# A change to a kernel

A Trainium2 kernel in raw Bass. Each change is traced through the code before it is run; then its result is given, and at the end why.

## The inputs

From the reference program:

~~~python
kernel_name = 'mk_gnn_preln_d2_gnn_r8_53ac95'
~~~

The reference program's inputs, by name, type and shape:

~~~text
x: float32 [6250, 256]
src: int32 [206250]
dst: int32 [206250]
edge_attr_64: float32 [206250, 64]
L0_gnn_W1: float32 [320, 512]
L0_gnn_b1: float32 [512]
L0_gnn_W2: float32 [512, 256]
L0_gnn_b2: float32 [256]
L1_gnn_w_neigh: float32 [256, 256]
L1_gnn_w_self: float32 [256, 256]
L1_gnn_b_self: float32 [256]
~~~

## The kernel

This version passes the check below. Parts that the changes do not touch are left out, as marked.

~~~python
from contextlib import ExitStack
import numpy as np
import concourse.bass as bass
from concourse import mybir
from concourse.alu_op_type import AluOpType as ALU
ACT = mybir.ActivationFunctionType
AX = mybir.AxisListType
F32 = mybir.dt.float32
F16 = mybir.dt.float16
BF16 = mybir.dt.bfloat16
I32 = mybir.dt.int32
U32 = mybir.dt.uint32
P = 128
def gnn_kernel(nc, x, src, dst, edges, w1, b1, w2, b2, wneighT, wselfT, bself, out):
    N, D = x.shape
# ... lines 16 to 19 left out
    CH = 8
    GE = CH * P
    G = -(-E // GE)
# ... lines 23 to 26 left out
    T = 2 * (-(-N // (2 * P)))
    NP = T * P
    TF = N // P
    REST = N - TF * P
    TN = TF + 1
    U = T // 2
    WIN = 48
    NW = -(-N // WIN)
    SLOTS = 6
    PARTS = 3
    FULL = G // SLOTS
    TAIL = G - FULL * SLOTS
    LAG = PARTS - 1
    H0 = 2, 2 + U
    XL = 8
    XPARTS = TF // XL
    SPAN = 4
    READY = 15
    AHEAD = 2
    EVEN = 64
    BODIES = (FULL - H0[0]) // SPAN
    REMAIN = G - (H0[0] + BODIES * SPAN) * SLOTS
    BESIDE = BODIES
    NEED = -(-4 * P // (SPAN * SLOTS))
    LIMIT = NEED, 4 * P - NEED * (SLOTS * H0[0] + READY - LAG)
    NM = 2 * P
    SL = P
    CB = NP // 2 // P
    CT = P // 2
    KEYS = 2 * TN
    SC = 8
    ST = CT // SC
    BC = SC // 2
    KB = 5
# ... lines 61 to 67 stand in the diff
    GC = 9
    GR = 2 * (P // GW) * GC
    WS = P // GW
# ... lines 71 to 79 stand in the diff
        for c in range(GC):
            quad_step.append(max(fetch_step[(g * GC + c + 1) * WS - 1] + LANDED, free))
        finish.append(quad_step[-1] // ST + 1)
    order = []
    for t in range(1, DT + 1):
        order.append(t - 1)
        order += [DT + g for g in range(GT) if finish[g] == t]
    place = {t: m for m, t in enumerate(order)}
    KEY0 = U // 2 - NK
    NOKEY = 1024.0
    SCALE = 2048.0
# ... lines 91 to 97 stand in the diff
        def sb(name, shape, dt):
            return ctx.enter_context(nc.sbuf_tensor(name, shape, dt))
        def sem(name):
            return ctx.enter_context(nc.semaphore(name))
        def sems(name, n=2):
            return [sem(f"{name}{q}") for q in range(n)]
        table = nc.dram_tensor("h1_table", (NP, 2 * D), F16).ap()
        xr = sb("xr", [P, T, D], F32)
        hreg = sb("hreg", [P, T, D], F32)
        h0T = hreg[:, :, :].rearrange("p t (h n) -> p t h n", h=DH)
        htab = hreg[:, :, :].rearrange("p t d -> p (t d)").bitcast(F16).rearrange("p (t d) -> p t d", t=T)
        sumT = hreg[:, :, :].rearrange("p t d -> p (t d)").rearrange("p (h n) -> p h n", h=DH)
        areg = sb("areg", [P, NP], F32)
        acc = areg
        unreached = areg[:, P * TN:P * T]
        adj = areg[:, :].bitcast(BF16)[:, 0:2 * P * TN].rearrange("p (q n h) -> p q n h", q=2, n=P)
        rs1 = sb("rs1", [P, T], F32)
        nm1 = sb("nm1", [P, T], F32)
        cntN = sb("cntN", [P, T], F32)
        invT = sb("invT", [P, T], F32)
        wide = sb("wide", [P, 5 * HID + 2 * GB * SL + max(G * CH, RING * WS * D - 5 * HID - 2 * GB * SL, 2 * KB * SL)], F32)
        relT = wide[:, 5 * HID + 2 * GB * SL:5 * HID + 2 * GB * SL + G * CH].rearrange("p (g c) -> p g c", c=CH)
        base = sb("base", [1, G], I32)
        flag = sb("flag", [1, 2], I32)
        kreg = sb("kreg", [P, 2, DB, SL], I32)
        pairs16 = kreg[:, :, :, :].rearrange("p k b s -> p (k b s)").bitcast(F16).rearrange(
            "p (k j d) -> p k j d", k=2, d=2)
        w1a = wide[:, 0:HID]
        w1b = wide[:, HID:3 * HID].rearrange("p (h n) -> p h n", h=DH)
        w2s = wide[:, 3 * HID:5 * HID].rearrange("p (h n) -> p h n", h=HB)
        gidx = wide[:, 5 * HID:5 * HID + 2 * GB * SL].bitcast(I32).rearrange("p (k b s) -> p k b s", k=2, b=GB)
        gidxf = wide[:, 5 * HID:5 * HID + 2 * GB * SL].rearrange("p (k b s) -> p k b s", k=2, b=GB)
        near = wide[:, 0:RING * WS * D].bitcast(F16).rearrange("p (r w d) -> p r w d", r=RING, d=2 * D)
        wns = sb("wns", [P, DH, D], F32)
        wss = sb("wss", [P, DH, D], F32)
        b1T = sb("b1T", [P, HB], F32)
        b2bc = sb("b2bc", [P, D], F32)
        bsbc = sb("bsbc", [P, D], F32)
        ident = sb("ident", [P, P], F32)
        ident16 = sb("ident16", [P, P], F16)
        ones = sb("ones", [P, P], F32)
        iota = sb("iota", [P, WIN], F32)
# ... lines 140 to 145 stand in the diff
        gchunki = sb("gchunki", [GR, 1], I32)
        gnode0 = sb("gnode0", [GR, GB], F32)
        gstart = sb("gstart", [GR, GB], U32)
        gshift = sb("gshift", [GR, GB], F32)
        oreg = sb("oreg", [P, 2, BW], F32)
        more = sb("more", [P, 2, BW], F16)
        hbuf = sb("hbuf", [P, 2, 2, D], F32)
        hids = sb("hids", [P, 2, HB, NM], F32)
        deg = sb("deg", [FE, NM], F32)
        h0buf = sb("h0buf", [P, 2, D], F32)
        aggn = sb("aggn", [P, 2, NM], F32)
        st6 = sb("st6", [P, 2, 2, 6], F32)
        mv = sb("mv", [P, 2, 2, 2], F32)
        ve = sb("ve", [P, 2, 2], F32)
        sd = sb("sd", [P, 2, 2], F32)
        rsq = sb("rsq", [P, 2, 2], F32)
        nmq = sb("nmq", [P, 2, 2], F32)
        epst = sb("epst", [P, 1], F32)
        ln0 = sb("ln0", [P, 6, T], F32)
        viol = sb("viol", [P, 11], F32)
        limit = sb("limit", [P, 2], F32)
        noplace = sb("noplace", [P, NK + 1], F32)
        wstart = sb("wstart", [P, 1], F32)
        relw = sb("relw", [P, CH], F32)
        tot = sb("tot", [T, 1], F32)
        totb = sb("totb", [T, CB], F32)
        startu = sb("startu", [P, DB], U32)
        key, away = oreg[:, 0, 0:KB * SL], oreg[:, 1, 0:KB * SL]
        wspace = wide[:, 5 * HID + 2 * GB * SL:]
        khi = wspace[:, 0:KB * SL].bitcast(I32)
        key16 = [wspace[:, KB * SL:2 * KB * SL].bitcast(F16)[:, 0:KB * SL], more[:, 0, 0:KB * SL]]
        lo16 = [wspace[:, KB * SL:2 * KB * SL].bitcast(F16)[:, KB * SL:2 * KB * SL], more[:, 1, 0:KB * SL]]
# ... lines 178 to 180 left out
        onekey = [h[:, SC * P:SC * (P + KEYS)].rearrange("p (c k) -> p c k", c=SC) for h in h16]
# ... lines 182 to 187 left out
        onenear = neigh16[:, 0:RING * WS * GW].rearrange("p (r w n) -> p r w n", r=RING, n=GW)
        nearkey = neigh16[:, BW:BW + GB * GR]
        nearsrc = aggn[:, :, :].rearrange("p q n -> p (q n)").bitcast(U32)[:, 0:GB * GR]
# ... lines 191 to 196 left out
        ones_top = ones[:, :].bitcast(BF16).rearrange("p (n d) -> p n d", d=2)[:, 0:FE, 1]
# ... lines 198 to 213 left out
        bank = [cpl[0][:, 0, :], cpl[0][:, 1, :], cpl[1][:, 0, :], cpl[1][:, 1, :]]
# ... lines 215 to 245 left out
        s_startp = sem("s_startp")
# ... lines 247 to 271 left out
        s_dense = sem("s_dense")
# ... lines 273 to 285 left out
        s_out = sems("s_out_", 3)
# ... lines 287 to 321 left out
        def nodes_of(part):
            return part * XL, (part + 1) * XL if part < XPARTS - 1 else T
# ... lines 324 to 343 left out
        def mask_repeated(pool, v):
            return pool.affine_select(out=v, in_=v, compare_op=ALU.is_ge, fill=-NOKEY * 8, base=-REPEATED,
                                      pattern=[[1, CH]] + [[0, 2]] * (len(v.shape) - 2), channel_multiplier=CH)
# ... lines 347 to 352 left out
        def _(sp):
# ... lines 354 to 389 left out
                        load_slots((SPAN - 1) * (part - AHEAD) + i + 1)
                    load_x(part)
                loop(sp, load_slots, (SPAN - 1) * (XPARTS - AHEAD) + 1, FULL)
                for q in range(TAIL - 1):
                    load(FULL, q)
                load(FULL, TAIL - 1, last_edge_rows)
            with sp.Else():
                for part in range(AHEAD, XPARTS):
                    load_x(part)
                def load_any(g, rows_of=None):
                    sp.wait_ge(a_group, g)
                    sp.dma_start(edg[:, 0, :, :].rearrange("p c f -> p (c f)"),
                                 edge_rows(g) if rows_of is None else rows_of).then_inc(a_edges, 16)
                loop(sp, load_any, 1, GF)
                load_any(GF, last_edge_rows)
            def store_h1(i, q):
                u = 2 * i + q
                sp.wait_ge(s_tab[q], i + 1)
                sp.dma_start(table[bass.ds(2 * u * P, 2 * P), :].rearrange("(t p) d -> p t d", p=P),
                             htab[:, bass.ds(2 * u, 2), :]).then_inc(n_table, 16)
            def store_two(i):
                store_h1(i, 0)
                store_h1(i, 1)
            loop(sp, store_two, 0, U // 2)
            store_h1(U // 2, 0)
            with sp.If(in_places(sp)):
                def result(t, m, q, n=P):
                    sp.wait_ge(s_res, m + 1)
# ... lines 418 to 424 stand in the diff
                sp.wait_ge(s_adj, ST)
                load_index_table(sp, raw1i[:, 0], n_raw, dst)
                load_index_table(sp, raw1i[:, 1], n_raw, src)
                def any_result(t, n=P):
                    sp.wait_ge(n_res, t + 1)
                    sp.dma_start(out[bass.ds(t * P, n), :], hbuf[0:n, 0, 0, :]).then_inc(n_out, 16)
                loop(sp, any_result, 0, TF)
                any_result(TF, REST)
                sp.wait_ge(n_out, 16 * TN)
        @block.gpsimd
        def _(pool):
            pool.memset(xr[:, TF:T, :], 0.0).then_inc(s_zero, 1)
            pool.memset(viol[:, :], 0.0)
            pool.memset(epst[:, :], EPS)
            pool.memset(ident[:, :], 0.0)
# ... lines 440 to 445 stand in the diff
                      allow_small_or_imprecise_dtypes=True)
            pool.iota(limit[:, :], pattern=[[LIMIT[0] * P, 2]], base=LIMIT[1], channel_multiplier=LIMIT[0],
                      allow_small_or_imprecise_dtypes=True)
            pool.iota(node0[:, :], pattern=[[2 * P, DB]], base=0, channel_multiplier=2,
# ... lines 450 to 456 stand in the diff
                               base=0, pattern=[[-1, P]], channel_multiplier=1)
            pool.drain()
            pool.tensor_copy(ident16[:, :], ident[:, :])
            for k in range(2):
                pool.affine_select(out=below[:, k, :], in_=below[:, k, :], compare_op=ALU.is_ge, fill=1.0,
                                   base=k * P, pattern=[[-2, P]], channel_multiplier=1)
                pool.affine_select(out=below_windows[:, k, :].rearrange("p (t c w) -> p t c w", t=2, c=GC),
# ... lines 464 to 469 stand in the diff
            pool.wait_ge(s_idx_act, CH)
            mask_repeated(pool, relP[:, GF, :, :]).then_inc(s_masked, 1)
            def add_b2(u):
                pool.wait_ge(s_h0, 2 * u + 2)
                v = xr[:, bass.ds(2 * u, 2), :]
                pool.tensor_tensor(v, v, b2bc[:, :].unsqueeze(1).broadcast_to([P, 2, D]), ALU.add).then_inc(s_b2, 1)
            with pool.If(in_windows(pool)):
                pool.wait_ge(s_w, 9 * 16)
                loop(pool, add_b2, 0, U)
            with pool.Else():
                pool.wait_ge(a_trc, CH)
                mask_repeated(pool, dstT0[:, GF, :]).then_inc(s_masked, 1)
                pool.wait_ge(s_w, 9 * 16)
                loop(pool, add_b2, 0, U)
            pool.wait_ge(s_start, 1)
            for b in range(DB):
                for k, v in enumerate((dst, src)):
                    pool.indirect_dma_start(kreg[:, k, b, :], None, v.rearrange("(e a) -> e a", a=1),
                                            bass.IndirectOffsetOnAxis(ap=startu[:, b:b + 1], axis=0)).then_inc(s_places, 16)
                if b % KB in PAUSES:
                    pool.wait_ge(s_places, 16 * 2 * (b + 1))
            for b in range(GB):
                for k, v in enumerate((dst, src)):
                    pool.indirect_dma_start(gidx[0:GR, k, b, :], None, v.rearrange("(e a) -> e a", a=1),
                                            bass.IndirectOffsetOnAxis(ap=gstart[:, b:b + 1], axis=0)).then_inc(s_near, 16)
            with pool.If(in_places(pool)):
                pool.wait_ge(n_table, 16 * U)
                pool.wait_ge(s_nearsrc, 1)
                for k in range(GT * GC * WS):
                    n, w = k // WS, k % WS
                    if w == 0 and n >= RING:
                        pool.wait_ge(s_burst, n - RING + 1)
                    pool.wait_ge(s_cplp, ST + 1 + fetch_step[k])
# ... lines 503 to 505 left out
            with pool.Else():
                pool.wait_ge(n_trc, 2 * CH)
                mask_repeated(pool, dstT1[:, GF, :]).then_inc(s_masked, 2)
                def any_group(n):
                    pool.wait_ge(n_table, 16 * U)
# ... lines 511 to 516 left out
        def _(act):
# ... lines 518 to 580 left out
            with act.If(in_windows(act)):
                def span(k):
                    begun, due = k >= 1, k >= 2
                    us = [u for u in range(SPAN * k, SPAN * (k + 1)) if u < U]
# ... lines 585 to 618 left out
            with act.Else():
# ... lines 620 to 630 left out
                loop(act, both_h0, 1, U)
# ... lines 632 to 643 left out
            def copy_keys(n):
                act.wait_ge(s_keytr, n + 1)
                act.activation(pairs16[:, 0, bass.ds(n * KB * P, KB * P), :],
                               bank16[:, 0:KB * P].unsqueeze(2).broadcast_to([P, KB * P, 2]), ACT.Copy).then_inc(s_keyT, 1)
            def copy_places(n):
                act.wait_ge(s_lotr, n + 1)
                act.activation(pairs16[:, 1, bass.ds(n * KB * P, KB * P), :],
                               bank16[:, 0:KB * P].unsqueeze(2).broadcast_to([P, KB * P, 2]), ACT.Copy).then_inc(s_loT, 1)
# ... lines 652 to 671 left out
            for n in range(NK - 1):
                layer0(KEY0 + n, n)
            hidden(U // 2 - 1, 0, own=1)
            hidden(U // 2 - 1, 1, own=1)
            copy_keys(NK - 1)
            for q in range(2):
                sd_of(U // 2 - 1, q)
            copy_places(NK - 1)
            hidden(U // 2, 0, own=2)
            hidden(U // 2, 1, own=2)
            def copy_counts(t, par, s):
                act.wait_ge(s_cplp, t * ST + s + 1)
                step = adj[:, par, :, :].rearrange("p n h -> p (n h)")[:, s * SC * KEYS:(s + 1) * SC * KEYS]
                act.activation(step.rearrange("p (a k) -> p a k", a=2),
                               cpl[s % 2][:, :, 0:BC * KEYS], ACT.Copy).then_inc(s_adj, 1)
# ... lines 687 to 696 left out
            for s in range(ST):
                if s < 2:
                    h1(U // 2 - 1, s)
                if s == 4:
                    sd_of(U // 2, 0)
                    h1(U // 2, 0)
                copy_counts(0, 0, s)
            act.wait_ge(s_tab[0], U // 2 + 1)
            act.wait_ge(s_tab[1], U // 2)
            with act.If(in_places(act)):
                for t in range(DT):
                    if t < DT - 1 and t > 0:
                        act.wait_ge(s_dense, t)
                    ends = [g for g in range(GT) if finish[g] == t]
                    for s in range(ST):
                        if t < DT - 1:
                            copy_counts(t + 1, (t + 1) % 2, s)
                        if t > 0 and s == 1:
                            h1_tile(t - 1, place[t - 1])
                        if t > 0 and s == 3:
                            copy_transposed(place[t - 1])
                        for g in ends:
                            if s == 4:
                                h1_tile(DT + g, place[DT + g])
                            if s == 5:
                                copy_transposed(place[DT + g])
                h1_tile(DT - 1, place[DT - 1])
                copy_transposed(place[DT - 1])
            with act.Else():
# ... lines 726 to 739 left out
                loop(act, self_part, 1, TN)
# ... lines 741 to 753 left out
                loop(act, copy_sums, 1, TN)
        @block.tensor
        def _(pe):
# ... lines 757 to 832 left out
            def complete_counts():
                pe.wait_ge(s_h0T, U)
# ... lines 835 to 886 left out
            with pe.Else():
# ... lines 888 to 894 left out
                loop(pe, h0tr, 1, U)
# ... lines 896 to 899 left out
                        else:
                            pe.wait_ge(s_edges[0], 16)
                        pe.wait_ge(a_oneh, g * NW + w + 1)
                        edge_sums(bank[0], 0).then_inc(a_sum, 1)
                any_group(0)
                loop(pe, any_group, 1, G)
                pe.wait_ge(s_w, 9 * 16)
                def any_layer0(i):
                    for part, *which in parts.values():
                        part(i, *which)
                any_layer0(0)
                loop(pe, any_layer0, 1, BESIDE)
                complete_counts()
            def part_hidden(k, b):
                for q in range(2):
                    hidden(BESIDE, k, b, q)
            part_hidden(0, 0)
            part_hidden(0, 1)
            pe.wait_ge(s_acc, 1)
            counts_by_node(4 * (BESIDE + 1), T).then_inc(s_cntp, 1)
            part_hidden(1, 0)
            pe.wait_ge(s_cnt, 1)
            pe.transpose(bank[1][0:T, 0:P], cntN[:, :], ident[:, :]).then_inc(s_cntT, 1)
            for k in range(2):
                pe.matmul(bank[0][:, 0:CB], below[:, k, :], cntN[:, :].rearrange("p (b k) -> p k b", k=2)[:, k, :],
                          start=(k == 0), stop=False)
            part_hidden(1, 1)
            pe.wait_ge(s_totb, 1)
# ... lines 928 to 935 stand in the diff
                    pe.wait_ge(s_keyT, n + 1)
                elif later(n):
                    pe.wait_ge(s_loT, n)
                for j in range(KB):
                    ins = pe.transpose(bank16[:, j * P:(j + 1) * P], v[:, j * SL:(j + 1) * SL], ident16[:, :])
                ins.then_inc(done, 1)
            def inverses(i):
                if i == BESIDE + 1:
                    pe.wait_ge(s_inv, 1)
                    pe.wait_ge(s_start, 1)
                else:
                    pe.wait_ge(s_agg[0], i)
                    pe.wait_ge(s_agg[1], i)
                for k in range(min(4, T - 4 * i)):
                    ins = pe.transpose(bank[0][:, k * P:(k + 1) * P], invT[:, 4 * i + k:4 * i + k + 1].broadcast_to([P, P]),
                                       ident[:, :])
                ins.then_inc(s_invp, 1)
            def layer0(i, n=None):
                all_hidden(i)
                inverses(i + 1)
                all_outer(i, 0)
                if n is not None:
                    key_transposes(n, key16[n % 2], s_keytr)
                all_outer(i, 1)
                if n is not None:
                    key_transposes(n, lo16[n % 2], s_lotr)
            inverses(BESIDE + 1)
            for q in range(2):
# ... lines 964 to 966 left out
            for n in range(NK):
                layer0(KEY0 + n, n)
            def near_transposes():
                pe.wait_ge(s_x1[1], U // 2)
                pe.wait_ge(s_hids[0], 2 * (U // 2) + 2)
                pe.wait_ge(s_nearin, 1)
                for k, o in enumerate((bank[7], bank[5])):
                    for b in range(GB):
                        ins = pe.transpose(o[:, b * GR:(b + 1) * GR], gidxf[0:GR, k, b, :], ident[0:GR, 0:GR])
                ins.then_inc(s_neartr, 1)
            def count_noplace():
                pe.wait_ge(s_x1[0], U // 2 + 1)
                pe.wait_ge(s_nopl, 1)
                pe.matmul(bank[6][0:1, 0:NK + 1], ones[:, 0:1], noplace[:, :], start=True, stop=True).then_inc(s_noplp, 1)
            def couples(t, s):
                n = t * ST + s
                pe.wait_ge(s_one, n + 1)
                if isinstance(n, int) and n < 2:
                    pe.wait_ge(s_loT, NK)
# ... lines 986 to 988 left out
                for c in range(SC):
                    ins = pe.matmul(cpl[q][:, c // BC, (c % BC) * KEYS:(c % BC + 1) * KEYS], onesrc[q][:, c, :],
                                    onekey[q][:, c, :], start=True, stop=True)
                ins.then_inc(s_cplp, 1)
            def dense(t, par, h0_, h1_):
                for h in range(h0_, h1_):
                    ins = pe.matmul(bank[4 + par], adj[:, par, :, h], htab[:, h, :], start=(h == 0), stop=(h == TN - 1))
# ... lines 996 to 1012 left out
            def near_sums(n):
                c, r = n % GC, n % RING
                if c == 0 and n > 0:
                    pe.wait_ge(s_res, place[DT + n // GC - 1] + 1)
                pe.wait_ge(s_rows[r], 16 * WS * (n // RING + 1))
                pe.wait_ge(s_onenear, n + 1)
                for w in range(WS):
                    ins = pe.matmul(bank[7][w * GW:(w + 1) * GW, :], onenear[:, r, w, :], near[:, r, w, :],
                                    start=(c == 0), stop=(c == GC - 1))
                ins.then_inc(s_burst, 1)
            all_hidden(U // 2, own=2)
            for s in range(ST):
                couples(0, s)
                if s == 1:
                    all_outer(U // 2, 0)
# ... lines 1028 to 1030 left out
            with pe.If(in_places(pe)):
                cut = [TN * s // ST for s in range(ST + 1)]
                for t in range(DT):
                    par = t % 2
                    pe.wait_ge(s_adj, t * ST + ST)
                    if t < 2:
                        pe.wait_ge(s_nearsrc, 1)
                    else:
                        pe.wait_ge(s_res, place[t - 2] + 1)
                    ends = [g for g in range(GT) if finish[g] == t]
                    for s in range(ST):
                        if t < DT - 1:
                            couples(t + 1, s)
                        if t == 0 and s == 5:
                            pe.wait_ge(s_tab[1], U // 2)
                            pe.wait_ge(s_tab[0], U // 2 + 1)
                        ins = dense(t, par, cut[s], cut[s + 1])
                        if s == ST - 1:
                            ins.then_inc(s_dense, 1)
                        if t > 0 and s == 2:
                            transposes(place[t - 1])
                        if t > 0 and s == 4:
                            products(place[t - 1], bank[5 - par])
                        for g in ends:
                            if s == 5:
                                transposes(place[DT + g])
                            if s == 6:
                                products(place[DT + g], bank[7])
                        for n, at in enumerate(quad_step):
                            if at == t * ST + s:
                                near_sums(n)
                transposes(place[DT - 1])
                products(place[DT - 1], bank[4 + (DT - 1) % 2])
            with pe.Else():
                pe.wait_ge(s_adj, ST)
# ... lines 1066 to 1087 left out
                loop(pe, self_part, 1, TN)
# ... lines 1089 to 1110 left out
                loop(pe, neigh, 1, TN)
        @block.vector
        def _(dve):
# ... lines 1114 to 1128 left out
            dve.tensor_scalar(viol[:, 6:7], viol[:, 2:3], viol[:, 4:5], -1.0, ALU.min, ALU.mult)
# ... lines 1130 to 1135 left out
            dve.tensor_copy(base[0:1, :], bank[6][0:1, 0:G]).then_inc(s_base, 1)
# ... lines 1137 to 1140 left out
            def layernorm0(part):
# ... lines 1142 to 1145 left out
                dve.tensor_tensor(ln0[:, 5, lo:hi], ln0[:, 4, lo:hi], ln0[:, 1, lo:hi], ALU.mult).then_inc(s_ln0, 1)
            def add_window(into, start, part):
                v = into[..., bass.ds(start, WIN)]
                return dve.tensor_tensor(v, v, part, ALU.add)
            def in_window(o, rel):
                return dve.tensor_tensor(o, iota[:, :].unsqueeze(1).broadcast_to([P, CH, WIN]),
# ... lines 1152 to 1157 left out
            def mean_edges(i, q):
# ... lines 1159 to 1161 left out
                dve.tensor_tensor(aggn[q * FE:(q + 1) * FE, q, :], acc[0:FE, bass.ds((2 * i + q) * NM, NM)], deg[:, :],
                                  ALU.mult).then_inc(s_agg[q], 1)
            def add_x(i, q):
# ... lines 1165 to 1167 left out
                dve.tensor_tensor(v, v, bank[6 + q][:, :].rearrange("p (t d) -> p t d", t=2), ALU.add).then_inc(s_x1[q], 1)
# ... lines 1169 to 1173 left out
            def variance(i, q):
# ... lines 1175 to 1178 left out
                dve.tensor_scalar(ve[:, q, :], mv[:, q, :, 1], EPS, None, ALU.add).then_inc(s_var1[q], 1)
# ... lines 1180 to 1183 left out
            def ln1(i, q):
# ... lines 1185 to 1187 left out
                dve.tensor_scalar(rsq[:, q, :], sd[:, q, :], SCALE, None, ALU.mult)
                dve.scalar_tensor_tensor(nmq[:, q, :], mv[:, q, :, 0], -SCALE, sd[:, q, :], ALU.mult,
                                         ALU.mult).then_inc(s_ln1[q], 1)
# ... lines 1191 to 1200 left out
            def keys(n):
                frm = kreg[:, 1, bass.ds(n * KB, KB), :].rearrange("p b s -> p (b s)")
                dve.wait_ge(s_places, 16 * 2 * KB * (n + 1))
# ... lines 1204 to 1206 left out
                dve.tensor_tensor(key.rearrange("p (b s) -> p b s", b=KB), kreg[:, 0, bass.ds(n * KB, KB), :],
                                  node0[:, bass.ds(n * KB, KB)].unsqueeze(2).broadcast_to([P, KB, SL]), ALU.subtract)
                dve.tensor_scalar(khi, frm, 7, None, ALU.arith_shift_right)
                dve.drain()
                dve.scalar_tensor_tensor(away, key, -1.0, key, ALU.add, ALU.mult)
                dve.scalar_tensor_tensor(lo16[n % 2], khi, -float(P), frm, ALU.mult, ALU.add)
                dve.scalar_tensor_tensor(key, key, float(TN), khi, ALU.mult, ALU.add)
                dve.drain()
                dve.tensor_scalar(away, away, 0.5, NOKEY, ALU.is_gt, ALU.mult)
                dve.drain()
                dve.tensor_reduce(noplace[:, bass.ds(n, 1)], away, AX.X, ALU.add)
                dve.scalar_tensor_tensor(key16[n % 2], key, NOKEY, away, ALU.min, ALU.max).then_inc(s_keys, 1)
            def mean_by(i, q):
                dve.wait_ge(s_invp, i - BESIDE)
                dve.wait_ge(s_hidp[q], 2 * i)
                dve.tensor_tensor(aggn[q * FE:(q + 1) * FE, q, :], acc[0:FE, (2 * i + q) * NM:(2 * i + q + 1) * NM],
                                  bank[0][0:FE, q * NM:(q + 1) * NM], ALU.mult).then_inc(s_agg[q], 1)
# ... lines 1224 to 1240 left out
            with dve.If(in_windows(dve)):
                def prepare(i, q):
                    in_window(oneh[:, q % PARTS, :, :], tile_pairs(relP, SLOTS * i + q)[:, :, 0]).then_inc(s_oneh[q], 1)
                def start_of(i, q):
                    return dve.value_load(base[0:1, bass.ds(SLOTS * i + q, 1)], min_val=0, max_val=N - 1)
                def add(i, q, start=None):
# ... lines 1247 to 1259 left out
                def step(i, q, between=()):
# ... lines 1261 to 1265 left out
                    if due:
                        add(*due, start)
# ... lines 1268 to 1275 left out
                def span(k, size=SPAN * SLOTS):
                    for j in range(SPAN * SLOTS):
                        between = [(part, k - back, *which) for at, back, part, *which in parts if at == j and k >= back]
                        if j == 6 and k + 1 < XPARTS:
                            between.append((layernorm0, k + 1))
# ... lines 1281 to 1288 left out
                for q in range(TAIL - LAG, TAIL):
                    add(FULL, q)
                dve.drain()
                dve.nop().then_inc(s_acc, 1)
            with dve.Else():
                dve.wait_ge(s_base, 1)
                for part in range(XPARTS):
                    layernorm0(part)
                dve.wait_ge(s_masked, 2)
                def any_group(g):
                    dve.memset(wstart[:, :], 0.0)
                    dve.drain()
                    with dve.Fori(0, NW) as w:
                        dve.tensor_scalar(relw[:, :], tile_of(dstT0, g), wstart[:, 0:1], None, ALU.subtract)
                        dve.drain()
                        dve.tensor_scalar(wstart[:, :], wstart[:, :], float(WIN), None, ALU.add)
                        in_window(oneh[:, 0, :, :], relw[:, :]).then_inc(a_oneh, 1)
                        dve.wait_ge(a_sum, g * NW + w + 1)
                        add_window(acc[:, :], w * WIN, bank[0][:, 0:WIN])
                        dve.drain()
                    dve.nop().then_inc(a_group, 1)
                any_group(0)
                loop(dve, any_group, 1, G)
                all_means(0, 0)
                all_means(0, 1)
                layer0(0)
                loop(dve, layer0, 1, BESIDE - 1)
                all_means(BESIDE, 0)
                all_means(BESIDE, 1)
                x1_stats(BESIDE - 1, 0)
                dve.drain()
                dve.nop().then_inc(s_acc, 1)
            dve.wait_ge(s_cntp, 1)
            dve.tensor_copy(cntN[:, :], bank[3][:, 0:T]).then_inc(s_cnt, 1)
            dve.wait_ge(s_cntT, 1)
# ... lines 1324 to 1329 stand in the diff
            dve.drain()
            dve.tensor_copy(gchunk[:, 0:1], gchunki[:, :])
            dve.drain()
            dve.tensor_scalar(gchunk[:, 1:2], gchunk[:, 0:1], float(GC), None, ALU.is_ge)
            dve.drain()
            dve.scalar_tensor_tensor(gchunk[:, 2:3], gchunk[:, 1:2], -float(GC), gchunk[:, 0:1], ALU.mult, ALU.add)
            dve.scalar_tensor_tensor(gchunk[:, 3:4], gchunk[:, 1:2], -1.0, gchunk[:, 0:1], ALU.mult, ALU.add)
            dve.drain()
            dve.tensor_scalar(gchunk[:, 2:3], gchunk[:, 2:3], float(SL), None, ALU.mult)
            dve.tensor_scalar(gchunk[:, 3:4], gchunk[:, 3:4], -float(P), None, ALU.mult)
            dve.tensor_scalar(gchunk[:, 4:5], gchunk[:, 1:2], 0.0, None, ALU.mult)
            dve.drain()
            dve.tensor_scalar(gnode0[:, :], gnode0[:, :], gchunk[:, 3:4], None, ALU.add)
            dve.wait_ge(s_startp, 1)
            dve.tensor_scalar(gstart[:, :], bank[1][0:GR, 0:GB], gchunk[:, 2:3], float(E - SL), ALU.add, ALU.min)
            dve.tensor_scalar(gshift[:, :], bank[1][0:GR, 0:GB], gchunk[:, 2:3], float(E - SL), ALU.add, ALU.subtract)
            dve.tensor_scalar(startu[:, :], bank[0][:, 0:DB], float(E - SL), None, ALU.min).then_inc(s_start, 1)
            ln1(BESIDE - 1, 0)
            x1_stats(BESIDE - 1, 1)
            low_part(BESIDE - 1, 0)
            ln1(BESIDE - 1, 1)
            low_part(BESIDE - 1, 1)
            for n in range(NK):
                layer0(BESIDE + n, n, means=mean_by)
            def twice(n, k):
                return pairs16[:, k, bass.ds(n * SC, SC), :]
            def one_hots(t, s):
                n = t * ST + s
                q = s % 2
                if not isinstance(n, int) or n >= 2:
                    dve.wait_ge(s_cplp, n - 1)
                for o, k, size in ((onesrc, 1, P), (onekey, 0, KEYS)):
                    ins = dve.tensor_tensor(o[q].rearrange("p c (v d) -> p c v d", d=2),
                                            iota16[:, 0:size].rearrange("p (v d) -> p v d", d=2).unsqueeze(1)
                                            .broadcast_to([P, SC, size // 2, 2]),
                                            twice(n, k).unsqueeze(2).broadcast_to([P, SC, size // 2, 2]), ALU.is_equal)
                ins.then_inc(s_one, 1)
            def near_in():
                dve.wait_ge(s_near, 16 * 2 * GB)
                late = [spare[0:GR, b * SL:(b + 1) * SL] for b in range(GB - 1)] + [unreached[0:GR, 0:SL]]
                dve.drain()
                for b in range(GB):
                    dve.tensor_scalar(late[b], iota16[0:GR, :], gshift[:, b:b + 1], -NOKEY * 8, ALU.is_lt, ALU.mult)
                dve.tensor_copy(gidxf[0:GR, 1, :, :], gidx[0:GR, 1, :, :])
                dve.drain()
                for b in range(GB):
                    ins = dve.scalar_tensor_tensor(gidxf[0:GR, 0, b, :], gidx[0:GR, 0, b, :], gnode0[:, b:b + 1],
                                                   late[b], ALU.subtract, ALU.add)
                ins.then_inc(s_nearin, 1)
            def near_out():
                dve.wait_ge(s_neartr, 1)
                dve.tensor_copy(nearkey, bank[7][:, 0:GB * GR])
                dve.tensor_scalar(nearsrc, bank[5][:, 0:GB * GR], 0.0, None, ALU.max).then_inc(s_nearsrc, 1)
                dve.drain()
                out_of = spare[:, 0:GB * GR]
                dve.scalar_tensor_tensor(out_of, nearkey, 1.0 - GW, nearkey, ALU.add, ALU.mult)
                dve.drain()
# ... lines 1387 to 1392 stand in the diff
            mean_by(last, 0)
            dve.wait_ge(s_loT, 1)
            dve.wait_ge(s_keys, NK)
            one_hots(0, 0)
            x1_stats(last - 1, 0)
            x1_stats(last - 1, 1)
            ln1(last - 1, 0)
            ln1(last - 1, 1)
            one_hots(0, 1)
            near_in()
            one_hots(0, 2)
            low_part(last - 1, 0)
            one_hots(0, 3)
            x1_stats(last, 0)
            ln1(last, 0)
            one_hots(0, 4)
            low_part(last - 1, 1)
            near_out()
            for s in range(5, ST):
                one_hots(0, s)
            low_part(last, 0)
            dve.wait_ge(s_loT, NK)
            dve.wait_ge(s_noplp, 1)
            dve.tensor_reduce(viol[0:1, 1:2], bank[6][0:1, 0:NK + 1], AX.X, ALU.add)
            dve.drain()
            dve.tensor_scalar(flag[0:1, 1:2], viol[0:1, 1:2], NOKEY * (P * (DB * SL + GB * GR) - E), 1.0, ALU.not_equal,
                              ALU.mult).then_inc(s_flag1, 1)
            with dve.If(in_places(dve)):
                def sum_parts(t, m, done, count, frm):
                    dve.wait_ge(done, count)
                    if later(m):
                        dve.wait_ge(s_trp, m)
                    inv = invT[:, bass.ds(t, 1)]
                    dve.tensor_scalar(sumN[:, :], frm[:, 0:D], inv, None, ALU.mult)
                    dve.drain()
                    dve.scalar_tensor_tensor(sumN[:, :], frm[:, D:2 * D], inv, sumN[:, :], ALU.mult,
                                             ALU.add).then_inc(s_sumN, 1)
                def result(t, m, q, stored, frm):
                    dve.wait_ge(s_outq, m + 1)
                    if stored is not None:
                        dve.wait_ge(s_out[q], 16 * stored)
                    dve.scalar_tensor_tensor(finished[q], frm[:, 0:D], 1.0 / SCALE, bsbc[:, :], ALU.mult, ALU.add)
                    dve.drain()
                    dve.tensor_tensor(finished[q], finished[q], tile_of(xr, t), ALU.add).then_inc(s_res, 1)
                def one_near(n):
                    if n >= RING:
                        dve.wait_ge(s_burst, n - RING + 1)
                    dve.tensor_tensor(onenear[:, n % RING, :, :], iota16[:, 0:GW].unsqueeze(1).broadcast_to([P, WS, GW]),
                                      nearkey[:, n * WS:(n + 1) * WS].unsqueeze(2).broadcast_to([P, WS, GW]),
                                      ALU.is_equal).then_inc(s_onenear, 1)
                for t in range(DT):
                    par = t % 2
                    ended = [g for g in range(GT) if finish[g] == t - 1]
                    ends = [g for g in range(GT) if finish[g] == t]
                    for s in range(ST):
                        if t < DT - 1:
                            one_hots(t + 1, s)
                        if t > 0 and s == 1:
                            sum_parts(t - 1, place[t - 1], s_dense, t, bank[5 - par])
                        for g in ends:
                            if s == 3:
                                sum_parts(DT + g, place[DT + g], s_burst, GC * (g + 1), bank[7])
                        for g in ended:
                            if s == 0:
                                result(DT + g, place[DT + g], 2, g or None, bank[7])
                        if t > 0 and s == 7:
                            result(t - 1, place[t - 1], 1 - par, (t - 1) // 2 or None, bank[5 - par])
# ... lines 1460 to 1467 stand in the diff
                dve.memset(sumT, 0.0)
                dve.wait_ge(n_raw, 8 * 16)
                for k in range(2):
                    for b, m in ((0, G0), (1, G1)):
                        dve.tensor_copy(raw1[0:m, k, b, :], raw1i[0:m, k, b, :])
                dve.drain()
                dve.nop().then_inc(n_rawf, 1)
                def self_add(t):
                    dve.wait_ge(n_selfp, t + 1)
                    v = tile_of(xr, t)
                    dve.scalar_tensor_tensor(v, bank[5][:, 0:D], 1.0 / SCALE, v, ALU.mult, ALU.add).then_inc(n_self, 1)
                    dve.drain()
                    dve.tensor_tensor(v, v, bsbc[:, :], ALU.add)
                loop(dve, self_add, 0, TN)
                dve.wait_ge(s_masked, 3)
                with dve.Fori(0, G) as g:
                    dve.memset(wstart[:, :], 0.0)
                    dve.drain()
                    with dve.Fori(0, NW) as w:
                        dve.tensor_scalar(relw[:, :], tile_of(dstT1, g), wstart[:, 0:1], None, ALU.subtract)
                        dve.drain()
                        dve.tensor_scalar(wstart[:, :], wstart[:, :], float(WIN), None, ALU.add)
                        in_window(oneb, relw[:, :]).then_inc(n_oneb, 1)
                        dve.wait_ge(n_sum, g * NW + w + 1)
                        add_window(sumT, w * WIN, bank[0][:, 0:DH * WIN].rearrange("p (h w) -> p h w", h=DH))
                        dve.drain()
                    dve.nop().then_inc(n_group, 1)
                dve.drain()
                dve.nop().then_inc(n_done, 1)
                def any_result(t):
# ... lines 1498 to 1500 left out
                    dve.scalar_tensor_tensor(hbuf[:, 0, 0, :], bank[6][:, 0:D], invT[:, bass.ds(t, 1)], tile_of(xr, t),
                                             ALU.mult, ALU.add).then_inc(n_res, 1)
                any_result(0)
                loop(dve, any_result, 1, TN)
# ... lines 1505 to 1507 left out
def kernel(**inputs):
# ... lines 1509 to 1514 left out
    for name in _INS:
        a = _np.asarray(inputs[name])
        a = _np.ascontiguousarray(a.T if name in _TRANSPOSED else a)
        arrays[f"in_{name}_dram"] = a
        args.append(nc.dram_tensor(f"in_{name}_dram", a.shape, _mybir.dt.from_np(a.dtype), kind="ExternalInput").ap())
# ... lines 1520 to 1524 left out
~~~

## The check

Each version is built for the chip and then run in the instruction-level simulator with its race detector on. The run must end, and the outputs must be finite and agree with the reference within bounds. A version can fail by a data race, a semaphore race, a deadlock, NaN or inf, wrong values, a read of memory that it has not written, or a refusal by the build. The simulator fills memory that was never written with NaN and refuses most reads of bytes that still belong to an earlier tile.

## Change 1, to the kernel above

~~~diff
--- before.py
+++ after.py
@@ -61,7 +61,7 @@
     PAUSES = 2, 4
     GB = 5
     DB = CB - GB
-    DT = 2 * DB
+    DT = 2 * DB - 1
     GT = TN - DT
     NK = DB // KB
     GW = 32
@@ -71,9 +71,9 @@
     RING = 5
     BW = 7 * SL
     STEPS = DT * ST
-    PACE = 11
+    PACE = 5, 4
     LANDED = 3
-    fetch_step = [k * 10 // PACE for k in range(GT * GC * WS)]
+    fetch_step = [k * PACE[1] // PACE[0] for k in range(GT * GC * WS)]
     quad_step, finish = [], []
     for g in range(GT):
         free = (finish[-1] + 1) * ST + 3 if finish else 0
@@ -91,7 +91,7 @@
     EPS = 1e-5
     assert 0 < TAIL < SLOTS and G1 < P and FULL > H0[1] and U % SPAN == 1 and U % 2 == 1
     assert TF % XL == 0 and XPARTS * SPAN == U - 1 and XL == 2 * SPAN and XPARTS == BODIES - 1 and FE == 64 and NP >= N + WIN
-    assert finish[-1] < DT - 1 and len(order) == TN and max(fetch_step) < STEPS - ST and T == TN + 1 and DB % KB == 0 and CB == U and BC * KEYS <= 512
+    assert finish[-1] < DT - 1 and len(order) == TN and DT + 2 * GB == TN and max(fetch_step) < STEPS - ST and T == TN + 1 and DB % KB == 0 and CB == U and BC * KEYS <= 512
     assert KEY0 == BESIDE + 1 and PAUSES[-1] == KB - 1 and E < 2 ** 24 and GR <= P and GB * GR <= 512
     ctx = ExitStack()
     with ctx:
@@ -140,6 +140,8 @@
         iota16 = sb("iota16", [P, P], F16)
         below = sb("below", [P, 2, P], F32)
         tiles_before = sb("tiles_before", [T, CB], F32)
+        tiles_near = sb("tiles_near", [T, GB], F32)
+        totn = sb("totn", [T, GB], F32)
         below_windows = sb("below_windows", [P, 2, GR], F32)
         node0 = sb("node0", [P, DB], F32)
         gchunk = sb("gchunk", [GR, 5], F32)
@@ -418,7 +420,7 @@
                     sp.dma_start(out[t * P:t * P + n, :], finished[q][0:n, :]).then_inc(s_out[q], 16)
                 for m, t in enumerate(order):
                     result(t, m, t % 2 if t < DT else 2, REST if t == TN - 1 else P)
-                sp.wait_ge(s_out[0], 16 * (DT // 2))
+                sp.wait_ge(s_out[0], 16 * -(-DT // 2))
                 sp.wait_ge(s_out[1], 16 * (DT // 2))
                 sp.wait_ge(s_out[2], 16 * GT)
             with sp.Else():
@@ -440,6 +442,7 @@
             pool.memset(ones[:, :], 1.0)
             pool.memset(below[:, :, :], 0.0)
             pool.memset(tiles_before[:, :], 0.0)
+            pool.memset(tiles_near[:, :], 0.0)
             pool.iota(iota[:, :], pattern=[[1, WIN]], base=0, channel_multiplier=0,
                       allow_small_or_imprecise_dtypes=True)
             pool.iota(iota16[:, :], pattern=[[1, P]], base=0, channel_multiplier=0,
@@ -450,7 +453,7 @@
                       allow_small_or_imprecise_dtypes=True)
             pool.memset(below_windows[:, :, :], 0.0)
             pool.iota(gchunki[:, :], pattern=[[0, 1]], base=0, channel_multiplier=1)
-            pool.iota(gnode0[:, :], pattern=[[2 * P, GB]], base=2 * P * DB, channel_multiplier=GW,
+            pool.iota(gnode0[:, :], pattern=[[2 * P, GB]], base=P * DT, channel_multiplier=GW,
                       allow_small_or_imprecise_dtypes=True)
             pool.drain()
             pool.affine_select(out=ident[:, :], in_=ident[:, :], compare_op=ALU.not_equal, fill=1.0,
@@ -464,6 +467,8 @@
                                    in_=below_windows[:, k, :].rearrange("p (t c w) -> p t c w", t=2, c=GC),
                                    compare_op=ALU.is_ge, fill=1.0, base=k * P, pattern=[[-P, 2], [0, GC], [-GW, P // GW]],
                                    channel_multiplier=1)
+            pool.affine_select(out=tiles_near[:, :], in_=tiles_near[:, :], compare_op=ALU.is_ge, fill=1.0,
+                               base=-DT, pattern=[[-2, GB]], channel_multiplier=1)
             pool.affine_select(out=tiles_before[:, :], in_=tiles_before[:, :], compare_op=ALU.is_ge, fill=1.0,
                                base=0, pattern=[[-2, CB]], channel_multiplier=1).then_inc(s_const, 1)
             pool.memset(acc[:, :], 0.0).then_inc(s_const, 1)
@@ -928,8 +933,8 @@
             pe.matmul(bank[0][:, 0:CB], ones[0:T, :], totb[:, :], start=False, stop=True)
             for k in range(2):
                 pe.matmul(bank[1][0:GR, 0:GB], below_windows[:, k, :],
-                          cntN[:, :].rearrange("p (b k) -> p k b", k=2)[:, k, DB:CB], start=(k == 0), stop=False)
-            pe.matmul(bank[1][0:GR, 0:GB], ones[0:T, 0:GR], totb[:, DB:CB], start=False, stop=True).then_inc(s_startp, 1)
+                          cntN[:, DT:TN].rearrange("p (b k) -> p k b", k=2)[:, k, :], start=(k == 0), stop=False)
+            pe.matmul(bank[1][0:GR, 0:GB], ones[0:T, 0:GR], totn[:, :], start=False, stop=True).then_inc(s_startp, 1)
             def key_transposes(n, v, done):
                 pe.wait_ge(s_keys, n + 1)
                 if done is s_lotr:
@@ -1324,6 +1329,7 @@
             dve.tensor_reduce(tot[:, :], bank[1][0:T, 0:P], AX.X, ALU.add)
             dve.tensor_scalar(invT[:, :], cntN[:, :], 1.0, None, ALU.max)
             dve.drain()
+            dve.tensor_scalar(totn[:, :], tiles_near[:, :], tot[:, 0:1], None, ALU.mult)
             dve.tensor_scalar(totb[:, :], tiles_before[:, :], tot[:, 0:1], None, ALU.mult).then_inc(s_totb, 1)
             dve.reciprocal(invT[:, :], invT[:, :]).then_inc(s_inv, 1)
             dve.tensor_scalar(gchunki[:, :], gchunki[:, :], 2, None, ALU.arith_shift_right)
@@ -1387,6 +1393,9 @@
                 dve.tensor_scalar(out_of, out_of, 0.5, NOKEY, ALU.is_gt, ALU.mult)
                 dve.drain()
                 dve.tensor_reduce(noplace[:, NK:NK + 1], out_of, AX.X, ALU.add)
+                dve.drain()
+                dve.scalar_tensor_tensor(noplace[:, NK:NK + 1], cntN[:, DT:DT + 1], NOKEY, noplace[:, NK:NK + 1], ALU.mult,
+                                         ALU.add)
                 dve.drain()
                 dve.nop().then_inc(s_nopl, 1)
             last = U // 2
@@ -1460,8 +1469,9 @@
                         for n, at in enumerate(quad_step):
                             if at - 2 == t * ST + s:
                                 one_near(n)
-                sum_parts(DT - 1, place[DT - 1], s_dense, DT, bank[5])
-                result(DT - 1, place[DT - 1], 1, DT // 2 - 1, bank[5])
+                par = (DT - 1) % 2
+                sum_parts(DT - 1, place[DT - 1], s_dense, DT, bank[4 + par])
+                result(DT - 1, place[DT - 1], par, (DT - 1) // 2, bank[4 + par])
             with dve.Else():
                 dve.wait_ge(n_table, 16 * U)
                 dve.tensor_scalar(invT[:, :], invT[:, :], 1.0 / SCALE, None, ALU.mult)
~~~

### Trace

1. The diff in its order.
   - `DT` 2*DB → 2*DB-1, with `GT = TN - DT`.
   - `PACE` 11 → (5, 4); `fetch_step`, and through it `quad_step`, `finish`, `order`, `place`.
   - One more assert term.
   - New SBUF `tiles_near`, `totn`, each [T, GB].
   - Final wait on `s_out[0]`.
   - Pool memset and affine_select of `tiles_near`; base of `gnode0`.
   - PE near-start matmuls into bank[1] from `cntN[:, DT:TN]` and `totn`.
   - DVE writes `totn`; `noplace[:, NK]` gains a term; the tail takes `par`.

2. Sizes. The asserts give TF = 8X, U = 4X+1, BESIDE = X+1, NK = (U-5)/5 and KEY0 = U//2-NK = X+2. Then 2X - (4X-4)/5 = X+2, so X = 6. Hence U = 25, T = 50, TN = 49, CB = 25, DB = 20, GB = 5, NK = 4. DT goes 40 → 39 and GT 9 → 10. ST = 8, WS = 4, GC = 9, RING = 5, GR = 72. The new term holds: 39+10 = 49.

3. Does `tiles_near` select the right tiles? The value is q - 39 - 2b; it keeps 0 when that is ≥ 0 and fills 1 otherwise, so tiles q < 39+2b count. `cntN[:, 39:49]` has 10 columns, split into b = 5, k = 2, which matches `below_windows`. `gnode0` is 256b + 4992 + 32r; after `gchunk[:, 3:4]` it becomes 4992 + 256b + 128t + 32w. The starts and nodes agree.

4. Who writes the new tensors before they are read? The pool memset of `tiles_near` precedes `pool.drain()`, and its affine_select precedes the `tiles_before` one that increments `s_const`. `totn` is written after a drain that follows `tot`, and just before `totb` with `s_totb`. VectorE is a strict FIFO by the Trainium skill's "PSUM — Partial Sum Buffer", and PE waits `s_totb`. The two new tensors hold 40 bytes a partition. The operands are SBUF fp32, legal for their engines.

5. Is tile 39 counted twice? Key block 19 still places its edges, and the near part places them too. Unplaced slots fall by cnt(39), and `cntN[:, DT:DT+1]` times NOKEY adds that back per node before `count_noplace` sums partitions. Drains stand on both sides. The flag comparison remains correct.

6. Output waits. Even dense tiles 0..38 number 20 = -(-39//2), odd ones 19 = 39//2. The last tile, 38, has par 0, bank[4] and stored (38)//2 = 19, which are the earlier stores on `s_out[0]`. These agree.

7. Schedule, last quad of each group: `fetch_step[36(g+1)-1]+3`.
   - k = 35: 28+3 = 31, finish 4.
   - k = 71: 56+3 = 59, finish 8.
   - k = 107: 428//5 = 85, +3 = 88, finish 12.
   - Continuing: 117, 146, 175, 203, 232, 261, 290, finish 15, 19, 22, 26, 30, 33, 37.
   
   37 < 38 holds, max fetch_step 287 < 304 holds, and len(order) = 39+10 = 49. The asserts pass.

8. How many quads of one group share a step through `free`? For g = 1 free = 43: the quads at 34, 37, 40, 43 become 43, so four of them (n = 9..12). `one_near(12)` needs s_burst ≥ 8; nine near_sums are done by step 31. This group is fine.

9. Group g = 3 has free = (12+1)*8+3 = 107. Its k values 111, 115, 119, 123, 127, 131 give 88, 92, 95, 98, 101, 104; plus 3: 91, 95, 98, 101, 104, 107. All six become 107, and the next is 111. So n = 27..32 all have quad_step 107. RING is 5, so six quads share a step in a ring of five. Does something wait in a circle?

10. DVE side: `if at - 2 == t * ST + s: one_near(n)` puts n = 27..32 at step 105, t = 13, s = 1, after `one_hots(14, 1)`. `one_near(32)` first executes `dve.wait_ge(s_burst, n - RING + 1)`, which is s_burst ≥ 28. That needs `near_sums(27)` to have completed.

11. PE side: `near_sums(27)` is issued at step 107, t = 13, s = 3, after `couples(14, 2)` and `couples(14, 3)`. `couples(14, 2)` has n = 114 and executes `pe.wait_ge(s_one, n + 1)`, 115. DVE has issued one-hots through n = 113, so s_one is 114; `one_hots(14, 2)` stands behind `one_near(32)` in DVE's queue. PE thus waits at step 106 for DVE, while DVE waits at step 105 for PE's step 107. s_burst stands at 27. No other line increments `s_burst` or `s_one` among those printed.

12. Did the passing pace have this? At k*10//11 the last quads are 34, 67, 100, 133, ... For g = 1 free = 51, and the quads at 38, 42, 45, 49 share 51, while the next is 53. The other groups have a smaller gap from last quad to free, at most 16 steps at 3.6 steps a quad. Five or fewer share a step, so the ring never needs a burst of the same step. The new pace of 3.2 steps a quad together with a 19-step gap (88 to 107) creates the sixth.

13. Can ordering freedom rescue it? Both queues execute waits in program order; the circle depends on counts, not on timing. Group 8 repeats it (free 251, k = 311 gives 248+3 = 251). The branch is `in_places`, the path the count of step 5 leads to for inputs that fit; the predicate's own lines are left out.

14. Weighing: the tile bookkeeping and the outputs agree. The one fault is certain on every schedule inside the places branch: DVE at `one_near(32)` and PE at `couples(14, 2)` are expected to wait for each other for ever, before any comparison of outputs.

Verdict before the run: it deadlocks (chance of passing: 4 in 100).

### Result

The version deadlocked.

~~~text
DeadlockException: Deadlock detected!
simulate(): machine quiescent with 19 timeline(s) still parked — deadlock:
  core 0 I-10269: parked on SemWait { wait: SyncWait { sync_type: semaphore, id: 187, ant_name: Some("s_one"), wait_mode: sem_ge_imm, wait_value: Some(115), wait_reg: None }, receive_overhead_ns: 12 }
  core 0 I-1342: parked on SemWait { wait: SyncWait { sync_type: semaphore, id: 203, ant_name: Some("s_burst"), wait_mode: sem_ge_imm, wait_value: Some(28), wait_reg: None }, receive_overhead_ns: 8 }
  core 0 I-20407: parked on SemWait { wait: SyncWait { sync_type: semaphore, id: 203, ant_name: Some("s_burst"), wait_mode: sem_ge_imm, wait_value: Some(28), wait_reg: None }, receive_overhead_ns: 7 }
[cut]
~~~

## Trying a fix

Step 11 found this fault: `s_one` 115 is PE's wait in `couples(14, 2)`, and `s_burst` 28 is DVE's in `one_near(32)`. A repair must keep quad n at least two steps behind quad n - `RING`, since `one_near` runs two steps early.

~~~diff
--- before.py
+++ after.py
@@ -79,5 +79,6 @@
         free = (finish[-1] + 1) * ST + 3 if finish else 0
         for c in range(GC):
-            quad_step.append(max(fetch_step[(g * GC + c + 1) * WS - 1] + LANDED, free))
+            quad_step.append(max(fetch_step[(g * GC + c + 1) * WS - 1] + LANDED, free,
+                                 *[q + 2 for q in quad_step[-RING:-RING + 1]]))
         finish.append(quad_step[-1] // ST + 1)
     order = []
~~~

Quad 32 moves from step 107 to 109 and quad 77 from 251 to 253; their successors stand at 111 and 255, so no `finish` or `order` entry moves. At step 107 DVE issues its one-hots before `one_near(32)`, so PE can reach `near_sums(27)`. Neither `RING` nor any buffer grows. The remaining risk is a fault in the changed tile bookkeeping or the odd tail, which the deadlock kept from being compared; the trace found both consistent. Chance of passing: 85 in 100.

The patched version passed the check.

The run confirms that two quads, n = 32 and n = 77, moved by two steps each, remove the deadlock, and that `finish[-1] < DT - 1` still holds; the patched version was not run on a chip. The patch cures the fault. It keeps `PACE`, the 39 dense tiles and `RING`, adds no semaphore wait, and gives up only the earlier place of those two quads. No other printed place needs mending.

## Why change 1 failed

The rule comes from the code: DVE issues `one_near(n)` two steps before PE's `near_sums(n)` and needs `near_sums(n - RING)` first. PE reaches that one only after the one-hots of its own step. Every quad must therefore stand at least two steps behind the quad `RING` = 5 before it. Sharing a step among five or fewer is not enough: a sixth quad one step later would also close the circle.

The unchanged `max(..., free)` line was protected by `PACE = 11`: in group 1 four quads share step 51 and the next stand at 53 and beyond.

A chip would hang too. The circle depends on counts and not on timing, and the Trainium skill's "Debugging Trainium Hangs" lists unsatisfiable semaphore waits as a cause.

The trace in hindsight. The prediction was right. Steps 9 to 11 decided it and hold. A recount confirms the finishes 4, 8, 12, 15, 19, 22, 26, 30, 33, 37, and six quads sharing step 251 in group 8. Step 12 tests only how many quads share a step, which is weaker than the two-step spacing that the code needs; its conclusion for the old pace holds. The trace left out Pool's own wait on `s_burst`, a further victim and not a cause. Step 13 rested on the unprinted `in_places` predicate, and the result settles that the branch was entered. What steps 3 to 6 found on tile 39, `totn` and the output waits is supported by the patched version, which differs from the failing one only in the schedule line.

To carry over. When a change alters the pace or clamp of a build-time schedule that feeds a ring from an engine running ahead, and the consumer also waits in every step for other work in that engine's queue, list the scheduled steps of every group. Check that each item stands at least the producer's lead behind the item one ring depth before it; counting how many share one step is not enough.
